# A change to a kernel

A Trainium2 kernel in raw Bass. Each change is traced through the code before it is run; then its result is given, and at the end why.

## The inputs

From the reference program:

~~~python
kernel_name = 'mk_gnn_resnorm_d2_gnn_r16_2f83c0'
~~~

The reference program's inputs, by name, type and shape:

~~~text
x: float32 [2500, 128]
src: int32 [82500]
dst: int32 [82500]
edge_attr_100: float32 [82500, 100]
edge_weight: float32 [82500]
L0_gnn_mlp_w1: float32 [6, 100, 128]
L0_gnn_mlp_b1: float32 [6, 128]
L0_gnn_mlp_w2: float32 [6, 128, 128]
L0_gnn_mlp_b2: float32 [6, 128]
L0_gnn_conv_w1: float32 [6, 128, 128]
L0_gnn_conv_w2: float32 [6, 128, 128]
L0_gnn_conv_b2: float32 [6, 128]
L0_gnn_lin_w: float32 [6, 128, 128]
L0_gnn_lin_b: float32 [6, 128]
L1_gnn_W1: float32 [3, 128, 128]
L1_gnn_b1: float32 [3, 128]
L1_gnn_W2: float32 [3, 128, 128]
L1_gnn_b2: float32 [3, 128]
L1_gnn_eps: float32 [3]
~~~

## The kernel

This version passes the check below. Parts that the changes do not touch are left out, as marked.

~~~python
import concourse.bass as bass
from concourse import mybir
from contextlib import ExitStack
import math
P = 128
N = 2500
E = 82500
F = 128
G = 100
L0 = 6
L1 = 3
TPG = 4
GE = TPG * P
M = 3
U = 168
J = U // M
BLK = 125
BLOCKS = -(-N // BLK)
NP_GROUPS = J
NQ_GROUPS = J * (M - 1)
REAL = -(-E // GE)
# ... lines 22 to 24 left out
assert QT <= NQ_GROUPS * TPG
AS, RS = 4, 7
assert J * (M - 1) % RS == 0 and U % AS == 0 and J % 2 == 0
BG = -(-REAL // L0)
BT = BG * TPG
NG = BG * L0
# ... lines 31 to 34 left out
CLEARS, REC_LOADS, REC_RING = 13, 4, 3
REC_STARTS = [c * RT // REC_LOADS for c in range(REC_LOADS + 1)]
REC_MAX = -(-RT // REC_LOADS)
CLEAR_PARTS = 16
# ... lines 39 to 46 stand in the diff
NP = NCH * CH
START_MAX = N
NCOL = N + WIN
AGG = N + PWIN
NB = NP // P
PAD = 2 * TPG
AHEAD = NCH
LEAD = 4
# ... lines 55 to 61 stand in the diff
RANK_CHUNKS = [(b, min(b + RANK_BLOCKS, BLOCKS)) for b in range(0, BLOCKS, RANK_BLOCKS)]
CUTOFF = 10.0
LN2 = math.log(2.0)
XCLAMP = 40.0
LOG_MAX = 50.0
LN_EPS = 1e-5
EW_W1, EW_W2, EW_N = 0, F, 2 * F
ONES_ROW = 96
G1 = 112
NW_CW2, NW_LIN, NW_NEXT, NW_CB2, NW_LB, NW_N = 0, F, 2 * F, 3 * F, 3 * F + 1, 3 * F + 2
GW_W1, GW_W2, GW_B1, GW_B2, GW_EPS, GW_N = 0, F, 2 * F, 2 * F + 1, 2 * F + 2, 2 * F + 3
# ... lines 73 to 79 stand in the diff
def use_of(u):
    return u // M * (M - 1) + u % M - 1
def group_of(use):
    return use // (M - 1) * M + use % (M - 1) + 1
def added_before(step):
    return sum(not permuted(u) for u in range(step - ADD_LAG))
def gathers_of(g):
    return max(0, min(TPG, QT - g * TPG))
def permuted(u):
    return u % M == 0
def gnn_program(nc, xT_d, srcc_d, dst_d, plan_d, ew_d, attr_d, rec_d, edge_w_d, b2_d, first_w_d, node_w_d, gin_w_d,
# ... lines 91 to 94 left out
    perm_d = nc.dram_tensor("permuted", [PT * P, REC], f32, kind="Internal").ap()
    attrp_d = nc.dram_tensor("attr_permuted", [NP_GROUPS, G1, GE], f32, kind="Internal").ap()
    select_d = nc.dram_tensor("src_select", [NP_GROUPS, P, GE], f32, kind="Internal").ap()
    table_d = [nc.dram_tensor(f"node_table{i}", [NP, F], f32, kind="Internal").ap() for i in range(2)]
    with ExitStack() as ctx:
        def sb(name, shape, dt=f32):
            return ctx.enter_context(nc.sbuf_tensor(name, shape, dt))
        def psum(name, n):
            return [ctx.enter_context(nc.psum_tensor(f"{name}{i}", [P, 512], f32)) for i in range(n)]
        def sem(name):
            return ctx.enter_context(nc.semaphore(name))
# ... lines 106 to 120 left out
        edge_w = sb("edge_w", [P, EW_N])
# ... lines 122 to 124 left out
        node_w = sb("node_w", [P, NW_N])
# ... lines 126 to 136 left out
        shift = sb("shift", [P, 1])
        pshift = sb("pshift", [P, 1])
# ... lines 139 to 141 left out
        span_max = sb("span_max", [P, 1])
        span_i = sb("span_i", [P, 1], i32)
        span_s = sb("span_s", [P, 1], i32)
# ... lines 145 to 151 left out
        ends, ends_all, span = (scratch[:, (4 * TPG + 2 * i) * NG:(4 * TPG + min(2 * i + 2, 5)) * NG] for i in range(3))
# ... lines 153 to 179 left out
        low_hot = sb("low_hot", [P, 2, LOW], bf16)
        pair_hot = sb("pair_hot", [P, 2, NB * WIN], bf16)
        upper, ident_16 = low_hot[:, 0, :], low_hot[:, 1, :]
        dst_hot = sb("dst_hot", [P, 2, TPG, WIN], bf16)
        ones_mat = sb("ones_mat", [P, P], bf16)
# ... lines 185 to 190 left out
        most_edges = sb("most_edges", [P, NCH + 1])
        most_edges_i = sb("most_edges_i", [P, 1], i32)
        buffers = sb("buffers", [P, AS + 2, GE])
        attr = buffers[0:G1, 0:AS]
        select = buffers[:, AS:AS + 2]
# ... lines 196 to 202 left out
        assert spare_at + 2 * RT + BLOCKS + 1 <= 5 * GE + 40
# ... lines 204 to 209 left out
        assert NG + EARLY + PT <= GE and 2 * PT <= GE and RS >= NCH + 2
        win_now = sb("win_now", [P, WIN])
        pwin_now = sb("pwin_now", [P, PWIN])
        xc = sb("xc", [P, 2, GE])
        first_w = xc[:, 1, 0:F]
        ex_msg = sb("ex_msg", [P, 4, GE])
        ex, msg = ex_msg[:, 0:2, :], ex_msg[:, 2:4, :]
        stage_one, step_one = ex[:, 0, :], ex[:, 1, :]
# ... lines 218 to 224 left out
        select_hot = xc[:, :, :].rearrange("p b n -> p (b n)").bitcast(bf16).rearrange("p (b n) -> p b n", b=2)[:, :, 0:GE]
        hot = sb("hot", [P, (M - 1) * TPG, WIN])
        phot = sb("phot", [P, TPG, PWIN])
# ... lines 228 to 240 stand in the diff
        ends_reduced, cosine_done, ready = sem("ends_reduced"), sem("cosine_done"), sem("ready")
        length_set, rec_in, perm_clear = sem("length_set"), slot_sems("rec_in", REC_LOADS), sem("perm_clear")
        buckets_set, rank_sum, rank_used = sem("buckets_set"), sem("rank_sum"), sem("rank_used")
# ... lines 244 to 254 left out
        attr_in, rows_in = slot_sems("attr_in", AS), slot_sems("rows_in", RS)
        select_in, node_rows_in = slot_sems("select_in", 2), sem("node_rows_in")
        src_in = sem("src_in")
        mm1_done, log_done, ssp_done = (slot_sems(s) for s in ("mm1_", "log_", "ssp_"))
        mm2_done, msg_done, agg_done, add_done = (slot_sems(s) for s in
                                                            ("mm2_", "msg_", "agg_", "add_"))
        exp_done = sem("exp_done")
# ... lines 262 to 264 left out
        win_set, count_slices = sem("win_set"), sem("count_slices")
        shift_set = sem("shift_set")
# ... lines 267 to 271 left out
        proj_done, proj_copied = sem("proj_done"), sem("proj_copied")
# ... lines 273 to 276 left out
        x_in, h_kept = sem("x_in"), sem("h_kept")
# ... lines 278 to 303 left out
            def did(self, op):
                op.then_inc(self.sem, 1)
                self.n += 1
            def sync(self):
                self.eng.wait_ge(self.sem, self.n)
        class Uses:
# ... lines 310 to 322 left out
            def wait(self, sems, u):
                self.eng.wait_ge(sems[u % M], self.value(u))
            def wait_part(self, t, u):
                self.eng.wait_ge(part_added[t], self.value(u))
            def wait_step(self, sem, u):
                self.eng.wait_ge(sem, self.reg(U, u + 1))
# ... lines 329 to 332 left out
            def wait_attr(self, u):
                self.eng.wait_ge(attr_in[u % AS], self.reg(U // AS, u // AS + 1, 16))
            def wait_select(self, u):
                self.eng.wait_ge(select_in[u // M % 2], self.reg(J // 2, u // M // 2 + 1, 16))
        def wait_rows(eng, done, u):
# ... lines 338 to 342 left out
            eng.wait_ge(rows_in[use % RS], eng.snap(done * (each - absent[0]) + landed))
# ... lines 344 to 360 left out
        def _(sp):
# ... lines 362 to 373 left out
            sp.dma_start(node_w[:, :], node_w_d[0]).then_inc(node_w_in, 16)
# ... lines 375 to 379 left out
            for c in range(REC_LOADS):
                first, end = REC_STARTS[c], REC_STARTS[c + 1]
                if c >= REC_RING:
                    wait_scattered(sp, c - REC_RING)
                sp.dma_start(rec[:, c % REC_RING, 0:end - first, :], rec_d[:, first:end, :]).then_inc(rec_in[c], 16)
# ... lines 385 to 387 left out
            def store_turned(g):
                sp.wait_ge(perm_kept, g + 1)
                sp.dma_start(attrp_d[g], kept_attr[g % KEEP][0:G1, :]).then_inc(perm_stored[g % KEEP], 16)
# ... lines 391 to 402 left out
            K = load_passes(sp)
            def node_rows(half, rows_stored, rows_used):
                sp.wait_ge(table_in, rows_stored)
                sp.wait_ge(mm2_done[(U - 1) % M], rows_used)
                sp.dma_start(table.rearrange("p (b f) -> p b f", f=F), table_blocks[half]).then_inc(node_rows_in, 16)
            def edge_loads(layer):
                half = sp.snap(layer & 1)
                with sp.Fori(0, K) as k:
                    uses = Uses(sp, layer * K + k).ready(-4, 0, 4)
                    for u in range(U):
# ... lines 413 to 420 left out
                        uses.wait(mm1_done, u - AS)
                        if permuted(u):
                            g = u // M
                            sp.dma_start(attr[:, u % AS, :], attrp_d[g]
                                         ).then_inc(attr_in[u % AS], 16)
                            uses.wait(mm2_done, u - 2 * M)
# ... lines 427 to 429 left out
                        else:
                            g = use_of(u)
                            sp.dma_start(attr[:, u % AS, :], attr_d[g]
                                         ).then_inc(attr_in[u % AS], 16)
            with sp.Fori(0, L0) as layer:
                edge_loads(layer)
                with sp.If(layer < L0 - 1):
                    sp.wait_ge(add_done[(U - 1) % M], (layer + 1) * (K * J) + PRIME)
                    edge_weights(layer + 1)
            sp.wait_ge(add_done[(U - 1) % M], L0 * (K * J) + PRIME)
            sp.dma_start(xT, xT_d).then_inc(x_in, 16)
            sp.wait_ge(node_w_in, 16 * (L0 + 1))
            sp.wait_ge(proj_done, (L0 + 1) * NCH)
# ... lines 443 to 447 left out
        def _(pool):
# ... lines 449 to 451 left out
            pool.memset(ones_mat[:, :], 1.0).then_inc(consts_set, 1)
# ... lines 453 to 486 left out
            K = load_passes(pool)
            def gather(layer, half, pair):
                pool.wait_ge(table_in, layer * (16 * NCH) + 16 * NCH)
                pool.sem_inc(gate, 1)
                with pool.Fori(0, K) as k:
                    uses = Uses(pool, layer * K + k)
                    def gather_uses(first, last):
                        for use in range(first, last):
                            uses.wait(msg_done, group_of(use - RS))
# ... lines 496 to 507 left out
            with pool.If(most > COUNT_MAX):
                each = load_each_passes(pool)
                with pool.Fori(0, L1) as g:
                    pool.wait_ge(table_in, g * (16 * NCH) + (L0 + 2) * (16 * NCH))
# ... lines 512 to 523 left out
        def _(pe):
# ... lines 525 to 528 left out
            def project(d, c, m, copied):
                pe.wait_ge(proj_copied, copied)
# ... lines 531 to 540 left out
            for i in range(2 * len(RANK_CHUNKS)):
                first, end = RANK_CHUNKS[i % len(RANK_CHUNKS)]
                if i >= len(ps_rank):
                    pe.wait_ge(rank_used, i + 1 - len(ps_rank))
# ... lines 545 to 561 left out
            K = load_passes(pe)
            def select_rows(uses, u, layer):
# ... lines 564 to 568 left out
                for t in range(TPG):
                    mm = pe.matmul(ps_g[:, t * F:(t + 1) * F], select[:, u // M % 2, t * P:(t + 1) * P],
                                   table[:, bass.ds(starts[t], F)], start=True, stop=True)
                mm.then_inc(select_done, 1)
            def second_product(uses, u, layer):
                if permuted(u):
                    select_rows(uses, u, layer)
                uses.wait(ssp_done, u)
                uses.wait(seeded, u)
                for t in range(TPG):
                    mm = pe.matmul(ps_w[u % 2][:, t * F:(t + 1) * F], hid[:, u % 2, t * P:(t + 1) * P],
                                   edge_w[:, EW_W2:EW_W2 + F], start=False, stop=(t == TPG - 1), skip_group_check=True)
                mm.then_inc(mm2_done[u % M], 1)
            def aggregate(uses, u):
                uses.wait(msg_done, u)
                if u % M == 1:
                    uses.wait_permuted(hot_done, u)
                uses.wait(add_done, u - 1)
                for t in range(TPG):
                    if permuted(u):
                        mm = pe.matmul(ps_a[:, t * PWIN:(t + 1) * PWIN], msg[:, u % 2, t * F:(t + 1) * F], phot[:, t, :],
                                       start=True, stop=True)
                    else:
                        mm = pe.matmul(ps_a[:, 0:WIN], msg[:, u % 2, t * F:(t + 1) * F], hot[:, (u % M - 1) * TPG + t, :],
                                       start=(t == 0), stop=(t == TPG - 1))
                mm.then_inc(agg_done[u % M], 1)
            def count_tile(uses, q):
                j, t = q // TPG, q % TPG
# ... lines 597 to 607 stand in the diff
                pe.matmul(ps_t[0], node_w[:, NW_CW2:NW_CW2 + F], aggT[:, bass.ds(start, CH)],
# ... lines 609 to 618 stand in the diff
                mm.then_inc(proj_done, 1)
            def prime(layer):
                pe.wait_ge(edge_w_in, layer * 32 + 32)
                pe.wait_ge(b1_set, layer + 1)
                pe.wait_ge(h_kept, layer * NCH + 1)
                for j in range(2):
                    for t in range(TPG):
                        mm = pe.matmul(ps_w[j][:, t * F:(t + 1) * F], ones_row[:, :], b2_row[:, :], start=(t == 0),
                                       stop=(t == TPG - 1), skip_group_check=True)
                mm.then_inc(primed, 1)
            def keep_turning(n):
                for i in range(n):
                    pe.matmul(ps_g[:, 0:GE], ones_mat[:, :], still[:, :].broadcast_to([P, GE]), start=True, stop=True)
            def late_chunks(layer, first):
                pe.wait_ge(picked_done, (layer + 1) * (K * J) + PRIME)
                pe.wait_ge(node_w_in, layer * 16 + 16)
                pe.wait_ge(add_done[(U - 1) % M], (layer + 1) * (K * J) + PRIME)
                for c in range(first, NCH + 2):
                    if c < NCH:
                        if c >= first + 2:
                            pe.wait_ge(n_ssp, layer * NCH + c - 1)
                        pe.matmul(ps_h[c % 2][:, :], node_w[:, NW_CW2:NW_CW2 + F], col(aggT, c),
# ... lines 641 to 644 left out
                    if first <= d < NCH:
# ... lines 646 to 648 left out
                        pe.matmul(ps_w[d % 2][:, :], node_w[:, NW_LIN:NW_LIN + F], hid[:, d % 2, :],
                                  start=True, stop=True).then_inc(n_prod2, 1)
                    d = c - 2
                    if d >= first:
                        pe.wait_ge(h_done, layer * NCH + d + 1)
                        project(d, d, node_w[:, NW_NEXT:NW_NEXT + F], layer * NCH + NCH + d + 1)
            pe.wait_ge(early_set, 1)
            with pe.Fori(0, L0) as layer:
                prime(layer)
                with pe.Fori(0, K) as k:
                    uses = Uses(pe, layer * K + k).ready(-1, -5)
                    for i in range(U):
# ... lines 661 to 671 stand in the diff
                        if i - 3 in EARLY_STEP:
                            with pe.If(early_step > 0):
# ... lines 674 to 681 stand in the diff
                                pe.wait_ge(node_w_in, layer * 16 + 16)
                                uses.wait(add_done, i - 1 - ADD_LAG)
                                uses.wait_count(count_added, counted_until(i) - 1)
                                chunk_prod1(pe.snap(early * CH - CH), layer * NCH + early)
                        if i - 2 in EARLY_STEP:
# ... lines 687 to 696 stand in the diff
                    late_chunks(layer, 0)
            def centre(r, c):
                pe.wait_ge(h_done, (r * L1 + L0) * NCH - (NCH - 1 - c) * r)
                if c >= len(ps_dev):
                    pe.wait_ge(ln_done, r * NCH + c + 1 - len(ps_dev))
                pe.matmul(ps_dev[c % len(ps_dev)], centring, col(hT, c), start=True, stop=False)
                pe.matmul(ps_dev[c % len(ps_dev)], centring, col(xT, c), start=False, stop=True).then_inc(ln_dev, 1)
            def variance(r, c):
                pe.wait_ge(ln_sq, r * NCH + c + 1)
                if r:
                    pe.wait_ge(h_done, (r * L1 + L0) * NCH)
                if c >= 2:
                    pe.wait_ge(ln_done, r * NCH + c - 1)
                pe.matmul(ps_w[c % 2][:, :], mean_mat[:, :], lg[:, c % 2, :], start=True, stop=True).then_inc(ln_var, 1)
            def sum_counts(c):
                if c >= 2:
                    pe.wait_ge(total_seen, c - 1)
                pe.matmul(ps_turn[c % 2][:, 0:nodes_in(c)], ones_mat[:, :], counts[:, NB, c * CH:c * CH + nodes_in(c)],
# ... lines 715 to 729 left out
            pe.wait_ge(proj_copied, (L0 + 1) * NCH + 2)
            layer_norm(0)
            def gin_prod1(g, c):
                pe.wait_ge(z_done, g * NCH + c + 1)
                if c >= 2:
                    pe.wait_ge(n_act, (g + L0) * NCH + c - 1)
                pe.matmul(ps_h[c % 2][:, :], gin_w[:, GW_W1:GW_W1 + F], xc[:, c % 2, :],
                          start=True, stop=True).then_inc(n_prod1, 1)
            def gin_prod2(g, c):
                pe.wait_ge(n_act, (g + L0) * NCH + c + 1)
                if c >= 2:
                    pe.wait_ge(h_done, (g + L0) * NCH + c - 1)
                pe.matmul(ps_w[c % 2][:, :], gin_w[:, GW_W2:GW_W2 + F], hid[:, c % 2, :],
                          start=True, stop=True).then_inc(n_prod2, 1)
            def turn(g, c):
# ... lines 745 to 762 left out
            with pe.If(most > COUNT_MAX):
                each = load_each_passes(pe)
                with pe.Fori(0, L1) as g:
                    for c in range(NCH):
                        pe.wait_ge(ln_done, NCH)
                        pe.wait_ge(h_done, g * NCH + L0 * NCH)
# ... lines 769 to 782 left out
            with pe.Else():
# ... lines 784 to 787 left out
                with pe.Fori(0, L1) as g:
                    early, late = range(0, NB - CH // P), range(NB - CH // P, NB)
                    sums(g, 0, 0, early)
                    pe.wait_ge(h_done, (g + L0) * NCH)
# ... lines 792 to 796 left out
                    for c in range(1, NCH + 1):
# ... lines 798 to 805 left out
                        if c < NCH:
                            sums(g, c, 2, range(NB // 2))
                            pe.wait_ge(h_done, (g + L0) * NCH + c)
# ... lines 809 to 821 left out
        def _(act):
            act.preload_act_table_set("natural_log_exp_and_others")
            act.sem_inc(proj_copied, 2)
            for s in log_done + seeded + [picked_done]:
                act.sem_inc(s, PRIME)
            def store(rows_of_chunk, c, copies, half):
                def to(table):
                    act.wait_ge(proj_copied, copies + 2)
# ... lines 830 to 838 left out
            def project(table, d, c, half):
                act.wait_ge(proj_done, table * NCH + d + 1)
                act.copy(stage[:, c, :], ps_t[d % 2]).then_inc(proj_copied, 1)
# ... lines 842 to 850 left out
            for g in range(NP_GROUPS):
# ... lines 852 to 855 left out
                act.copy(kept_select[g % KEEP], ps_w[g % 2][:, :]).then_inc(perm_kept, 1)
            K = load_passes(act)
            def chunk_softplus(done):
                act.wait_ge(n_clamp, done)
                act.activation(step_one, step_one, ACT.Exp).then_inc(n_exp, 1)
                act.wait_ge(n_exp, done)
                act.activation(step_one, step_one, ACT.Ln, bias=half_col[:, :], scale=0.5).then_inc(n_act, 1)
            def chunk_store(c, done, half):
                act.wait_ge(proj_done, done + NCH)
                act.wait_ge(table_in, (done + (NCH - 1)) * 16)
                act.copy(stage_one, ps_t[0]).then_inc(proj_copied, 1)
                store(stage_one, c, done + NCH, half)
            def keep_picked(uses, v):
                uses.wait_permuted(select_done, v)
                uses.wait(msg_done, v - M)
                act.copy(picked, ps_g[:, :]).then_inc(picked_done, 1)
            def seed(uses, v):
                uses.wait(msg_done, v - 2)
                act.copy(ps_w[v % 2][:, :].rearrange("p (t f) -> p t f", f=F),
                         seed_rows[:, :].unsqueeze(1).broadcast_to([P, TPG, F])).then_inc(seeded[v % M], 1)
            def late_chunks(layer, first, next_half):
                for c in range(first, NCH + 2):
                    if c < NCH:
                        act.wait_ge(n_clamp, layer * NCH + c + 1)
                        act.activation(xc[:, c % 2, :], xc[:, c % 2, :], ACT.Exp).then_inc(n_exp, 1)
                        act.wait_ge(n_exp, layer * NCH + c + 1)
                        act.activation(lg[:, c % 2, :], xc[:, c % 2, :], ACT.Ln, bias=half_col[:, :], scale=0.5
# ... lines 883 to 886 left out
            with act.Fori(0, L0) as layer:
                next_half = act.snap((layer + 1) & 1)
                act.wait_ge(primed, layer + 1)
                act.copy(seed_rows[:, :], ps_w[0][:, 0:F]).then_inc(seed_kept, 1)
                act.wait_ge(seed_kept, layer + 1)
                with act.Fori(0, K) as k:
                    uses = Uses(act, layer * K + k)
                    uses.ready(-1, -5)
                    for u in range(U):
# ... lines 896 to 899 left out
                                chunk_softplus(layer * NCH + load_early(act, EARLY_STEP.index(u - 1), 1))
                        if u - 3 in EARLY_STEP:
                            with act.If(early_step > 0):
# ... lines 903 to 918 stand in the diff
                    late_chunks(layer, 0, next_half)
                act.wait_ge(proj_done, layer * NCH + 2 * NCH)
                act.wait_ge(h_kept, layer * NCH + NCH + 1)
                act.dma_start(node_w[:, :], node_w_d[bass.ds(layer + 1, 1)].rearrange("a p t -> (a p) t")
                              ).then_inc(node_w_in, 16)
            act.wait_ge(table_in, (L0 + 1) * NCH * 16)
            def layer_norm(r):
                for c in range(NCH + 3):
                    if c < NCH:
# ... lines 928 to 930 left out
                        act.activation(lg[:, c % 2, :], ps_dev[c % len(ps_dev)], ACT.Square).then_inc(ln_sq, 1)
                    if 1 <= c <= NCH:
# ... lines 933 to 936 left out
                        act.activation(ex[:, d % 2, :], ps_w[d % 2][:, :], ACT.Ln, bias=eps_col[:, :]
                                       ).then_inc(ln_log, 1)
                        act.wait_ge(ln_log, r * NCH + d + 1)
                        act.activation(ex[:, d % 2, :], ex[:, d % 2, :], ACT.Exp, scale=-0.5).then_inc(ln_inv, 1)
# ... lines 941 to 944 left out
            def gin_relu(g, c):
                act.wait_ge(n_prod1, (g + L0) * NCH + c + 1)
                if c >= 2:
                    act.wait_ge(n_prod2, (g + L0) * NCH + c - 1)
                act.activation(hid[:, c % 2, :], ps_h[c % 2][:, :], ACT.Relu,
                               bias=gin_w[:, GW_B1:GW_B1 + 1]).then_inc(n_act, 1)
            def keep_turned(g, c):
# ... lines 952 to 954 left out
                act.copy(stage[:, c, :], ps_turn[c % 2][:, :]).then_inc(staged, 1)
# ... lines 956 to 966 left out
            with act.Else():
                for c in range(NCH - 1):
                    keep_turned(0, c)
                with act.Fori(0, L1) as g:
                    for c in range(NCH + 1):
                        if c == NCH - 1:
                            act.wait_ge(turned, g * NCH + NCH)
                            act.copy(stage[:, c, :], ps_turn[c % 2][:, :]).then_inc(staged, 1)
# ... lines 975 to 994 left out
            for c in range(NCH):
                act.wait_ge(out_prod, c + 1)
                act.copy(stage[:, c, :], ps_turn[c % 2][:, :]).then_inc(out_copied, 1)
# ... lines 998 to 1005 left out
            act.wait_ge(out_done, 16 * (NCH + (1 if N % P else 0)))
        @block.vector
        def _(dve):
# ... lines 1009 to 1014 left out
            dve.sem_inc(h_kept, 1)
# ... lines 1016 to 1025 left out
            dve.tensor_scalar(ends[:, 0, :], base_f[:, :], -1.0, None, ALU.mult).then_inc(ends_set, 1)
# ... lines 1027 to 1110 left out
            steps.did(dve.tensor_tensor(cut[:, :], cut[:, :], len_raw, ALU.mult))
            steps.sync()
            for c in range(REC_LOADS):
                first, end = REC_STARTS[c], REC_STARTS[c + 1]
                part = rec[:, c % REC_RING, 0:end - first, :]
                dve.wait_ge(rec_in[c], 16)
                steps.did(dve.scalar_tensor_tensor(out=part[:, :, COL_LOCAL], in0=block_f[:, first:end],
                                                   scalar=-float(BLK), in1=src_f[:, first:end], op0=ALU.mult, op1=ALU.add))
                steps.did(dve.tensor_scalar(part[:, :, COL_DST], dst_f[:, QT + first:QT + end], 1.0, None, ALU.add))
                steps.did(dve.tensor_copy(part[:, :, COL_CUT], cut[:, QT + first:QT + end]))
# ... lines 1121 to 1133 left out
            steps.did(dve.tensor_scalar(block_i[:, PAD:PAD + PT], tile_block[32:64, :], float(F), None, ALU.mult))
# ... lines 1135 to 1138 left out
            steps.did(dve.tensor_scalar(src_part, src_all[:, :], LOW.bit_length() - 1, None, ALU.arith_shift_right))
            steps.sync()
            steps.did(dve.tensor_scalar(src_pair[:, :], src_part, float(WIN), 1.0, ALU.mult, ALU.add))
            dve.wait_ge(ends_reduced, 1)
            steps.did(dve.tensor_scalar(base_f[:, :], ends_all[:, 0, :], -1.0, None, ALU.mult))
            steps.did(dve.tensor_tensor(span, ends_all[:, 0, :], ends_all[:, 1, :], ALU.add))
# ... lines 1145 to 1156 stand in the diff
                                               op0=ALU.is_ge, op1=ALU.mult))
            steps.did(dve.tensor_tensor(grouped, grouped, base_f[:, :].unsqueeze(2).broadcast_to([P, NG, TPG]),
                                        ALU.subtract))
            prepare_edge_weights(0)
# ... lines 1161 to 1174 left out
            steps.did(dve.tensor_scalar(pbase_f, dst_read, -1.0, float(FAR), ALU.mult, ALU.add))
            steps.sync()
            dve.scalar_tensor_tensor(out=pends[:, PT:2 * PT], in0=dst_read, scalar=0.0, in1=pbase_f,
                                     op0=ALU.is_gt, op1=ALU.mult).then_inc(pends_set, 1)
            dve.wait_ge(pends_reduced, 1)
            steps.did(dve.tensor_scalar(pbase_f, pends_all[:, PT:2 * PT], -1.0, float(FAR - 1), ALU.mult, ALU.add))
# ... lines 1181 to 1187 left out
            steps.did(dve.tensor_scalar(pspan_i[:, :], pspan_max[:, :], -float(FAR), None, ALU.add))
            steps.did(dve.scalar_tensor_tensor(out=sorted_dst[:, :], in0=pspan_max[:, :], scalar=float(FAR + PWIN),
# ... lines 1190 to 1203 left out
            K = load_passes(dve)
# ... lines 1205 to 1216 left out
            def weigh(uses, u):
                uses.wait_permuted(hot_equal, u)
                dve.tensor_tensor(hot[:, :, :], hot[:, :, :], windows_of(cut, use_of(u % U) * TPG, (M - 1) * TPG)[1],
                                  ALU.mult).then_inc(hot_done, 1)
            def add_window(uses, u):
                if permuted(u):
                    starts = load_starts(mybir.EngineType.DVE, pbase_i, u // M * TPG + PAD, START_MAX)
                    uses.wait(agg_done, u)
                    uses.wait(add_done, u - 1)
                    for t in range(TPG):
                        window = aggT[:, bass.ds(starts[t], PWIN)]
                        if t:
                            uses.wait_part(t - 1, u)
                        dve.tensor_tensor(window, window, ps_a[:, t * PWIN:(t + 1) * PWIN], ALU.add
                                          ).then_inc(part_added[t] if t < TPG - 1 else add_done[u % M], 1)
                else:
                    start = load_start(mybir.EngineType.DVE, base_i, use_of(u) + LEAD, START_MAX)
                    window = aggT[:, bass.ds(start, WIN)]
                    uses.wait(agg_done, u)
                    uses.wait(add_done, u - 1)
                    dve.tensor_tensor(window, window, ps_a[:, 0:WIN], ALU.add).then_inc(add_done[u % M], 1)
            def message(uses, turn, u):
                match(u)
                uses.wait(mm2_done, u)
                if permuted(u):
                    uses.wait_permuted(picked_done, u)
                    gathered = picked
                else:
                    wait_rows(dve, turn, u)
                    gathered = rows[:, use_of(u) % RS, :]
                dve.tensor_tensor(msg[:, u % 2, :], ps_w[u % 2][:, :], gathered, ALU.mult).then_inc(msg_done[u % M], 1)
                if u % M == 1:
# ... lines 1249 to 1257 stand in the diff
                dve.tensor_scalar(pwin_now[:, :], iota[:, 0:PWIN], pshift[:, :], None, ALU.add).then_inc(win_set, 1)
                dve.tensor_scalar(pbase_i[:, PAD:PAD + PT], pbase_kept, pshift[96:128, :], float(START_MAX), ALU.add,
                                  ALU.min).then_inc(win_set, 1)
                dve.tensor_scalar(shift[:, :], shift[:, :], float(WIN), None, ALU.add).then_inc(win_set, 1)
            def window_ready(turn):
                dve.wait_ge(win_set, turn * 6 + 6)
            def count_slices_now(b, n):
# ... lines 1265 to 1271 left out
                dve.tensor_scalar(below, rel_in, float(WIN), None, ALU.is_lt).then_inc(count_slices, 1)
                dve.tensor_tensor(pair_count[:, :], pair_count[:, :], rel_in, ALU.add).then_inc(count_slices, 1)
                dve.wait_ge(count_slices, n * 8 + 6)
                dve.scalar_tensor_tensor(out=inside, in0=rel_in, scalar=0.0, in1=below, op0=ALU.is_ge, op1=ALU.mult
                                         ).then_inc(count_slices, 1)
                dve.wait_ge(count_slices, n * 8 + 7)
                dve.tensor_tensor(pair_count[:, :], pair_count[:, :], inside, ALU.mult).then_inc(count_slices, 1)
                dve.wait_ge(count_slices, n * 8 + 8)
            def count_hot(uses, q):
                before = q - 2
                uses.wait_count(tile_counted[before % TPG], before // TPG)
                if q % TPG == 0:
                    win, dst = windows_of(rel_count, q, TPG)
                    dve.tensor_tensor(dst_hot[:, q // TPG % 2, :, :], win, dst, ALU.is_equal)
                dve.tensor_scalar(low_hot[:, q % 2, :], iota[:, 0:LOW], low_count[:, q:q + 1], None, ALU.is_equal)
                dve.tensor_scalar(pair_hot[:, q % 2, :], iota[:, 1:NB * WIN + 1], pair_count[:, q:q + 1], None,
                                  ALU.is_equal).then_inc(tile_hot[q % TPG], 1)
            def add_counts(uses, j, b):
                start = load_start(mybir.EngineType.DVE, base_i, b * BG + (j + LEAD), START_MAX)
                window = counts[:, :, bass.ds(start, WIN)]
                uses.wait_count(tile_counted[TPG - 1], j)
                uses.wait_count(count_added, j - 1)
                dve.tensor_tensor(window, window, ps_c.rearrange("p (b w) -> p b w", w=WIN), ALU.add
                                  ).then_inc(count_added, 1)
            def chunk_clamp(done):
                dve.wait_ge(n_prod1, done)
                dve.tensor_scalar(step_one, ps_t[0], node_w[:, NW_CB2:NW_CB2 + 1], XCLAMP, ALU.add, ALU.min
                                  ).then_inc(n_clamp, 1)
            def chunk_ssp(done):
                dve.wait_ge(n_act, done)
                dve.scalar_tensor_tensor(out=step_one, in0=ps_t[0], scalar=cb2_ln2[:, :],
                                         in1=step_one, op0=ALU.add, op1=ALU.max).then_inc(n_ssp, 1)
            def chunk_h(start, done):
# ... lines 1305 to 1311 stand in the diff
                with dve.If(layer < L0 - 1):
                    prepare_edge_weights(layer + 1)
            def late_chunks(layer, first):
                for c in range(first, NCH + 2):
                    if c < NCH:
                        dve.wait_ge(n_prod1, layer * NCH + c + 1)
                        dve.tensor_scalar(xc[:, c % 2, :], ps_h[c % 2][:, :], node_w[:, NW_CB2:NW_CB2 + 1],
                                          XCLAMP, ALU.add, ALU.min).then_inc(n_clamp, 1)
                    if first + 1 <= c <= NCH:
                        d = c - 1
                        dve.wait_ge(n_act, layer * NCH + d + 1)
                        dve.scalar_tensor_tensor(out=hid[:, d % 2, :], in0=ps_h[d % 2][:, :], scalar=cb2_ln2[:, :],
                                                 in1=lg[:, d % 2, :], op0=ALU.add, op1=ALU.max).then_inc(n_ssp, 1)
                    if c >= first + 2:
# ... lines 1326 to 1328 left out
                        dve.scalar_tensor_tensor(out=h, in0=ps_w[d % 2][:, :], scalar=node_w[:, NW_LB:NW_LB + 1], in1=h,
                                                 op0=ALU.add, op1=ALU.add).then_inc(h_done, 1)
                dve.sem_inc(h_kept, NCH - first)
            with dve.Fori(0, L0) as layer:
                dve.wait_ge(node_w_in, layer * 16 + 16)
                dve.tensor_scalar(cb2_ln2[:, :], node_w[:, NW_CB2:NW_CB2 + 1], -LN2, None, ALU.add
                                  ).then_inc(cb2_set, 1)
                clear_shift(layer)
# ... lines 1337 to 1343 stand in the diff
                    uses.ready(-1, -5)
                    turn = layer * K + k
                    counted = layer
# ... lines 1347 to 1360 stand in the diff
                                chunk_clamp(layer * NCH + load_early(dve, EARLY_STEP.index(i), 1))
                        if i - 1 in EARLY_STEP:
                            with dve.If(early_step > 0):
# ... lines 1364 to 1371 left out
                        for q in tiles_at(i):
                            count_hot(uses, q)
                        for q in tiles_at(i - 2):
# ... lines 1375 to 1384 stand in the diff
                    late_chunks(layer, 0)
                after_edges(layer)
                with dve.If(layer < L0 - 1):
                    dve.memset(aggT[:, :], 0.0).then_inc(agg_clear, 1)
            def layer_norm(r):
                for d in range(NCH):
                    dve.wait_ge(ln_inv, r * NCH + d + 1)
                    y, v, step = ex[:, d % 2, :], ps_w[d % 2][:, :], xc[:, d % 2, :]
                    for n, (out, in0, scalar, op, other) in enumerate((
                            (step, v, LN_EPS, ALU.add, y),
                            (step, step, -0.5, ALU.mult, y),
# ... lines 1396 to 1398 left out
                        dve.scalar_tensor_tensor(out=out, in0=in0, scalar=scalar, in1=other, op0=op, op1=ALU.mult
                                                 ).then_inc(ln_newton, 1)
                    dve.wait_ge(ln_newton, (r * NCH + d) * 3 + 3)
                    dve.tensor_tensor(col(hT, d), ps_dev[d % len(ps_dev)], step, ALU.mult).then_inc(ln_done, 1)
            dve.tensor_tensor(centring, ident, mean_mat[:, :], ALU.subtract).then_inc(centring_set, 1)
            for c in range(NCH):
                dve.wait_ge(total_summed, c + 1)
                dve.tensor_reduce(most_edges[:, c:c + 1], ps_turn[c % 2][:, 0:nodes_in(c)], AX.X, ALU.max
                                  ).then_inc(total_seen, 1)
# ... lines 1408 to 1414 stand in the diff
                dve.wait_ge(gin_w_in, g * 16 + 16)
                dve.tensor_scalar(eps1[:, :], gin_w[:, GW_EPS:GW_EPS + 1], 1.0, None, ALU.add).then_inc(eps1_set, 1)
            def gin_z(g, c):
                dve.wait_ge(eps1_set, g + 1)
                dve.wait_ge(agg_in, g * NCH + c + 3)
                if c >= 2:
                    dve.wait_ge(n_prod1, (g + L0) * NCH + c - 1)
                dve.scalar_tensor_tensor(out=xc[:, c % 2, :], in0=col(hT, c), scalar=eps1[:, :],
                                         in1=col(aggT, c), op0=ALU.mult, op1=ALU.add).then_inc(z_done, 1)
            def gin_h(g, c):
                dve.wait_ge(n_prod2, (g + L0) * NCH + c + 1)
                dve.tensor_scalar(col(hT, c), ps_w[c % 2][:, :], gin_w[:, GW_B2:GW_B2 + 1], None, ALU.add
                                  ).then_inc(h_done, 1)
            most = load_most_edges(dve)
            with dve.If(most > COUNT_MAX):
                each = load_each_passes(dve)
                with dve.Fori(0, L1) as g:
                    set_eps1(g)
                    dve.memset(aggT[:, :], 0.0).then_inc(agg_clear, 1)
                    clear_shift(g + L0)
# ... lines 1435 to 1441 stand in the diff
                            start = dve.value_load(base_i[0:1, bass.ds((t >> 2) + LEAD, 1)], min_val=0, max_val=START_MAX)
                            window_ready(L0 * K + g * each + k)
                            dve.wait_ge(each_add, n + 1)
# ... lines 1445 to 1448 left out
                            window = aggT[:, bass.ds(start, WIN)]
                            dve.wait_ge(each_agg, n + 1)
                            dve.tensor_tensor(window, window, ps_a[:, 0:WIN], ALU.add).then_inc(each_add, 1)
# ... lines 1452 to 1456 left out
                    dve.wait_ge(h_done, (g + L0 + 1) * NCH)
                    dve.sem_inc(gin_w_free, 1)
            with dve.Else():
                with dve.Fori(0, L1) as g:
# ... lines 1461 to 1473 left out
                    dve.wait_ge(h_done, (g + L0 + 1) * NCH)
                    dve.sem_inc(gin_w_free, 1)
            layer_norm(1)
def kernel(x, src, dst, edge_attr_100, edge_weight, L0_gnn_mlp_w1, L0_gnn_mlp_b1, L0_gnn_mlp_w2, L0_gnn_mlp_b2,
# ... lines 1478 to 1492 left out
    attr = padded(arr(edge_attr_100), REAL * GE)
    attr = np.concatenate([attr[:, :ONES_ROW], np.ones((REAL * GE, 1), np.float32), attr[:, ONES_ROW:],
                           np.zeros((REAL * GE, G1 - G - 1), np.float32)], axis=1)
    rec = np.ascontiguousarray(attr[QT * P:(QT + RT) * P, :REC].reshape(RT, P, REC).transpose(1, 0, 2))
    attr = np.ascontiguousarray(attr[:NQ_GROUPS * GE].reshape(NQ_GROUPS, GE, G1).transpose(0, 2, 1))
# ... lines 1498 to 1505 left out
    edge_w = np.concatenate([w1, arr(L0_gnn_mlp_w2)], axis=2)
    first_w = np.ascontiguousarray(arr(L0_gnn_conv_w1)[0])
    next_w = np.roll(arr(L0_gnn_conv_w1), -1, axis=0)
    edge_w = np.concatenate([edge_w, edge_w[:1]])
    b2_row = np.ascontiguousarray(arr(L0_gnn_mlp_b2)[:, None, :])
    b2_row = np.concatenate([b2_row, b2_row[:1]])
    node_w = np.concatenate([arr(L0_gnn_conv_w2), arr(L0_gnn_lin_w), next_w, arr(L0_gnn_conv_b2)[:, :, None],
                             arr(L0_gnn_lin_b)[:, :, None]], axis=2)
    node_w = np.concatenate([node_w, node_w[:1]])
# ... lines 1515 to 1529 left out
~~~

## The check

Each version is built for the chip and then run in the instruction-level simulator with its race detector on. The run must end, and the outputs must be finite and agree with the reference within bounds. A version can fail by a data race, a semaphore race, a deadlock, NaN or inf, wrong values, a read of memory that it has not written, or a refusal by the build. The simulator fills memory that was never written with NaN and refuses most reads of bytes that still belong to an earlier tile.

## Change 1, to the kernel above

~~~diff
--- before.py
+++ after.py
@@ -39,8 +39,10 @@
 KEEP = 4
 READ = 5
 COL_LOCAL, COL_DST, COL_CUT = 101, 102, 103
-WIN, PWIN = 32, 128
+WIN, PWIN, ONES = 24, 128, 32
 KMAX = N // WIN + 1
+WIN_MUL, WIN_SHIFT = 2731, 16
+assert all(span * WIN_MUL >> WIN_SHIFT == span // WIN for span in range(N + 1))
 FILL_CHUNK, FILL_FIRST = 4, 14
 CH = 512
 NCH = -(-N // CH)
@@ -55,7 +57,7 @@
 PRIME = 4
 EARLY_STEP = [72, 120, 159]
 EARLY = len(EARLY_STEP)
-ADD_LAG = 6
+ADD_LAG = 7
 COUNT_MAX = 255
 LOW = P
 RANK_BLOCKS = 2
@@ -73,7 +75,7 @@
 def count_steps():
     bounds, steps = [1] + EARLY_STEP, []
     for first, end in zip(bounds, EARLY_STEP):
-        steps += [first + 3 + 5 * j + t for j in range((end - first - 5) // 5) for t in range(TPG)]
+        steps += [first + 3 + 4 * j + t for j in range((end - first - 5) // 4) for t in (0, 0, 1, 2)]
     return steps[:BT]
 COUNT_STEP = count_steps()
 assert len(COUNT_STEP) == BT
@@ -228,13 +230,13 @@
         in_window = phot[:, :, :].rearrange("p t w -> p (t w)")[:, 0:3 * BT].rearrange("p (j q) -> p j q", j=3)
         lo = ex_msg[:, :, :].rearrange("p b n -> p (b n)").bitcast(bf16)[:, 0:NP]
         hi, mid, lo = parts = [hi_mid[:, 0, :], hi_mid[:, 1, :], lo]
-        ps_h, ps_w, (ps_a, ps_g) = (psum(name, 2) for name in ("ps_h", "ps_w", "ps_a"))
+        ps_h, ps_w, (ps_a, ps_g) = (psum(name, n) for name, n in (("ps_h", 3), ("ps_w", 2), ("ps_a", 2)))
         ps_turn = [ps_a, ps_g]
-        ps_rank = ps_h + ps_w + ps_turn
-        ps_pair = ctx.enter_context(nc.psum_tensor("ps_pair", [P, 1024], f32))
-        ps_t = [ps_pair[:, 0:512], ps_pair[:, 512:1024]]
+        ps_rank = ps_h[0:2] + ps_w + ps_turn
+        ps_pair = ctx.enter_context(nc.psum_tensor("ps_pair", [P, 512], f32))
+        ps_t = [ps_pair[:, :], ps_h[2][:, :]]
         ps_c = ps_pair[:, 0:(NB + 1) * WIN]
-        ps_dev = [t[:, :] for t in ps_h] + ps_t
+        ps_dev = [t[:, :] for t in ps_h[0:2]] + ps_t
         dst_in, first_in, plan_in, consts_in, consts_set = (sem(s) for s in
             ("dst_in", "first_in", "plan_in", "consts_in", "consts_set"))
         pre, ends_set, bases_set = sem("pre"), sem("ends_set"), sem("bases_set")
@@ -597,11 +599,9 @@
                 uses.wait_count(tile_hot[t], j)
                 if t == 0:
                     uses.wait_count(count_added, j - 1)
-                for first in range(0, NB * WIN, 512):
-                    end = min(first + 512, NB * WIN)
-                    pe.matmul(ps_c[:, first:end], low_hot[:, q % 2, :], pair_hot[:, q % 2, first:end],
-                              start=(t == 0), stop=(t == TPG - 1), skip_group_check=True)
-                pe.matmul(ps_c[t * WIN:(t + 1) * WIN, NB * WIN:(NB + 1) * WIN], ones_mat[:, 0:WIN], dst_hot[:, j % 2, t, :],
+                pe.matmul(ps_c[:, 0:NB * WIN], low_hot[:, q % 2, :], pair_hot[:, q % 2, :],
+                          start=(t == 0), stop=(t == TPG - 1), skip_group_check=True)
+                pe.matmul(ps_c[t * ONES:(t + 1) * ONES, NB * WIN:(NB + 1) * WIN], ones_mat[:, 0:ONES], dst_hot[:, j % 2, t, :],
                           start=False, stop=(t == TPG - 1), skip_group_check=True).then_inc(tile_counted[t], 1)
             def chunk_prod1(start, done):
                 pe.wait_ge(proj_copied, done + (NCH + 1))
@@ -609,10 +609,11 @@
                           start=True, stop=True).then_inc(n_prod1, 1)
             def chunk_prod2(done):
                 pe.wait_ge(n_ssp, done)
-                pe.matmul(ps_t[1], node_w[:, NW_LIN:NW_LIN + F], step_one, start=True, stop=True
+                pe.matmul(ps_t[0], node_w[:, NW_LIN:NW_LIN + F], step_one, start=True, stop=True
                           ).then_inc(n_prod2, 1)
             def chunk_project(done):
                 pe.wait_ge(h_done, done)
+                pe.wait_ge(h_kept, done + 1)
                 for j in range(CH // P):
                     mm = pe.matmul(ps_t[0][:, j * P:(j + 1) * P], step_one[:, j * P:(j + 1) * P],
                                    node_w[:, NW_NEXT:NW_NEXT + F], start=True, stop=True)
@@ -661,11 +662,13 @@
                         if i in EARLY_STEP:
                             early_step = load_early(pe, EARLY_STEP.index(i))
                         uses.wait_attr(i)
-                        uses.wait(ssp_done, i - 2)
-                        pe.matmul(ps_h[i % 2][:, :], edge_w[0:G1, EW_W1:EW_W1 + F], attr[:, i % AS, :],
+                        if i == 2:
+                            pe.wait_ge(proj_copied, layer * NCH + (NCH + 2))
+                        uses.wait(ssp_done, i - 3)
+                        pe.matmul(ps_h[i % 3][:, :], edge_w[0:G1, EW_W1:EW_W1 + F], attr[:, i % AS, :],
                                   start=True, stop=True).then_inc(mm1_done[i % M], 1)
-                        if i >= 2:
-                            second_product(uses, i - 2, layer)
+                        if i >= 3:
+                            second_product(uses, i - 3, layer)
                         elif i == 1:
                             with pe.If(k < 1):
                                 keep_turning(FILL_FIRST)
@@ -674,8 +677,8 @@
                                 chunk_project(layer * NCH + load_early(pe, EARLY_STEP.index(i - 3), 1))
                         for q in tiles_at(i - 1):
                             count_tile(uses, q)
-                        if i >= 4:
-                            aggregate(uses, i - 4)
+                        if i >= 5:
+                            aggregate(uses, i - 5)
                         if i in EARLY_STEP:
                             with pe.If(early_step > 0):
                                 early = load_early(pe, EARLY_STEP.index(i), 1)
@@ -687,10 +690,10 @@
                             with pe.If(early_step > 0):
                                 chunk_prod2(layer * NCH + load_early(pe, EARLY_STEP.index(i - 2), 1))
                     uses = Uses(pe, layer * K + k)
-                    for i in range(U, U + 4):
-                        if i - 2 < U:
-                            second_product(uses, i - 2, layer)
-                        aggregate(uses, i - 4)
+                    for i in range(U, U + 5):
+                        if i - 3 < U:
+                            second_product(uses, i - 3, layer)
+                        aggregate(uses, i - 5)
                 with pe.If(load_early(pe, EARLY - 1) > 0):
                     late_chunks(layer, EARLY)
                 with pe.Else():
@@ -903,16 +906,21 @@
                                 early = load_early(act, EARLY_STEP.index(u - 3), 1)
                                 chunk_store(act.snap(early - 1), layer * NCH + early, next_half)
                         uses.wait(mm1_done, u)
-                        act.activation(xc[:, u % 2, :], ps_h[u % 2][:, :], ACT.Exp).then_inc(exp_done, 1)
+                        uses.wait(ssp_done, u - 2)
+                        act.activation(xc[:, u % 2, :], ps_h[u % 3][:, :], ACT.Exp).then_inc(exp_done, 1)
                         uses.wait_step(exp_done, u)
                         act.activation(xc[:, u % 2, :], xc[:, u % 2, :], ACT.Ln, bias=half_col[:, :]
                                        ).then_inc(log_done[u % M], 1)
-                        if u >= 2 and permuted(u - 2):
-                            keep_picked(uses, u - 2)
-                        if u >= 1:
-                            seed(uses, u - 1)
+                        if u >= 3 and permuted(u - 3):
+                            keep_picked(uses, u - 3)
+                        if u >= 2:
+                            seed(uses, u - 2)
                     uses = Uses(act, layer * K + k)
-                    seed(uses, U - 1)
+                    for u in range(U, U + 3):
+                        if permuted(u - 3):
+                            keep_picked(uses, u - 3)
+                        if u - 2 < U:
+                            seed(uses, u - 2)
                 with act.If(load_early(act, EARLY - 1) > 0):
                     late_chunks(layer, EARLY, next_half)
                 with act.Else():
@@ -1145,12 +1153,12 @@
             steps.sync()
             steps.did(dve.tensor_reduce(span_max[:, :], span, AX.X, ALU.max))
             steps.sync()
-            steps.did(dve.tensor_copy(span_i[:, :], span_max[:, :]))
+            steps.did(dve.tensor_scalar(span_i[:, :], span_max[:, :], float(WIN_MUL), None, ALU.mult))
             dve.wait_ge(plan_in, 16)
             steps.did(dve.tensor_tensor(plan[:, 0:NG], base_f[:, :], plan[:, 0:NG], ALU.subtract))
             steps.did(dve.tensor_scalar(sorted_dst[:, :], span_max[:, :], float(WIN), None, ALU.is_lt))
             steps.sync()
-            steps.did(dve.tensor_scalar(span_s[:, :], span_i[:, :], WIN.bit_length() - 1, None, ALU.arith_shift_right))
+            steps.did(dve.tensor_scalar(span_s[:, :], span_i[:, :], WIN_SHIFT, None, ALU.arith_shift_right))
             steps.did(dve.tensor_reduce(slack[:, :], plan[:, 0:NG], AX.X, ALU.min))
             steps.sync()
             steps.did(dve.scalar_tensor_tensor(out=sorted_dst[:, :], in0=slack[:, :], scalar=0.0, in1=sorted_dst[:, :],
@@ -1249,9 +1257,10 @@
                     weigh(uses, u)
             def clear_shift(layer):
                 dve.memset(shift[:, :], 0.0).then_inc(shift_set, 1)
+                dve.memset(pshift[:, :], -float(PWIN)).then_inc(shift_set, 1)
             def window_starts(turn):
                 dve.tensor_scalar(win_now[:, :], iota[:, 0:WIN], shift[:, :], None, ALU.add).then_inc(win_set, 1)
-                dve.tensor_scalar(pshift[:, :], shift[:, :], float(PWIN // WIN), None, ALU.mult).then_inc(win_set, 1)
+                dve.tensor_scalar(pshift[:, :], pshift[:, :], float(PWIN), None, ALU.add).then_inc(win_set, 1)
                 dve.tensor_scalar(base_i[:, LEAD:LEAD + NG], base_f[64:96, :], shift[64:96, :], float(START_MAX), ALU.add, ALU.min
                                   ).then_inc(win_set, 1)
                 dve.wait_ge(win_set, turn * 6 + 3)
@@ -1305,7 +1314,7 @@
                 dve.wait_ge(n_prod2, done)
                 dve.wait_ge(h_kept, done)
                 for out, signal in ((step_one, h_done), (hT[:, bass.ds(start, CH)], h_kept)):
-                    dve.scalar_tensor_tensor(out=out, in0=ps_t[1], scalar=node_w[:, NW_LB:NW_LB + 1],
+                    dve.scalar_tensor_tensor(out=out, in0=ps_t[0], scalar=node_w[:, NW_LB:NW_LB + 1],
                                              in1=hT[:, bass.ds(start, CH)], op0=ALU.add, op1=ALU.add
                                              ).then_inc(signal, 1)
             def after_edges(layer):
@@ -1337,7 +1346,7 @@
                 with dve.Fori(0, K) as k:
                     dve.wait_ge(cb2_set, layer + 1)
                     dve.wait_ge(agg_clear, layer + 1)
-                    dve.wait_ge(shift_set, layer + 1)
+                    dve.wait_ge(shift_set, layer * 2 + 2)
                     window_starts(layer * K + k)
                     n = dve.snap(layer * K + k)
                     uses = Uses(dve, n)
@@ -1347,14 +1356,14 @@
                     for i in range(U):
                         if i in EARLY_STEP:
                             early_step = load_early(dve, EARLY_STEP.index(i))
-                        if i >= 5:
-                            add_window(uses, i - 5)
-                        if i >= 3:
-                            message(uses, turn, i - 3)
+                        if i >= 6:
+                            add_window(uses, i - 6)
+                        if i >= 4:
+                            message(uses, turn, i - 4)
                         uses.wait(log_done, i)
                         uses.wait(mm2_done, i - 2)
                         dve.scalar_tensor_tensor(out=hid[:, i % 2, :], in0=xc[:, i % 2, :], scalar=LOG_MAX,
-                                                 in1=ps_h[i % 2][:, :], op0=ALU.min, op1=ALU.max
+                                                 in1=ps_h[i % 3][:, :], op0=ALU.min, op1=ALU.max
                                                  ).then_inc(ssp_done[i % M], 1)
                         if i in EARLY_STEP:
                             with dve.If(early_step > 0):
@@ -1375,10 +1384,10 @@
                             if q % TPG == TPG - 1:
                                 add_counts(uses, q // TPG, counted)
                     uses = Uses(dve, layer * K + k)
-                    for i in range(U, U + 5):
-                        add_window(uses, i - 5)
-                        if i - 3 < U:
-                            message(uses, turn, i - 3)
+                    for i in range(U, U + 6):
+                        add_window(uses, i - 6)
+                        if i - 4 < U:
+                            message(uses, turn, i - 4)
                 with dve.If(load_early(dve, EARLY - 1) > 0):
                     late_chunks(layer, EARLY)
                 with dve.Else():
@@ -1408,7 +1417,7 @@
             dve.wait_ge(total_seen, NCH)
             steps.did(dve.tensor_reduce(most_edges[:, NCH:NCH + 1], most_edges[:, 0:NCH], AX.X, ALU.max))
             steps.sync()
-            dve.tensor_scalar(most_edges_i[:, :], most_edges[:, NCH:NCH + 1], 1.0 / WIN, float(COUNT_MAX + 1), ALU.mult,
+            dve.tensor_scalar(most_edges_i[:, :], most_edges[:, NCH:NCH + 1], 1.0 / ONES, float(COUNT_MAX + 1), ALU.mult,
                               ALU.min).then_inc(counts_ready, 1)
             layer_norm(0)
             def set_eps1(g):
@@ -1435,7 +1444,7 @@
                     with dve.Fori(0, each) as k:
                         dve.wait_ge(eps1_set, g + 1)
                         dve.wait_ge(agg_clear, g + (L0 + 1))
-                        dve.wait_ge(shift_set, g + (L0 + 1))
+                        dve.wait_ge(shift_set, g * 2 + (L0 + 1) * 2)
                         window_starts(L0 * K + g * each + k)
                         with dve.Fori(0, EACH) as t:
                             n = dve.snap(g * (each * EACH) + k * EACH + t)
~~~

### Trace

1. The hunks, in order.
 - Constants: `WIN` 32→24, `ONES = 32` added, `WIN_MUL, WIN_SHIFT` added, `ADD_LAG` 6→7.
 - `count_steps`: stride 5→4, two tiles share a step.
 - PSUM: `ps_h` has 3 tensors, `ps_pair` is 512 wide, `ps_t[1]` aliases `ps_h[2]`.
 - `count_tile`: one pair product, `ONES` rows for the degree product.
 - `chunk_prod2` and `chunk_h` move to `ps_t[0]`; `chunk_project` also waits on `h_kept`.
 - PE: `ps_h[i % 3]`, `ssp_done` at i-3, a `proj_copied` wait at i == 2, second product at lag 3, aggregate at lag 5.
 - ACT: new `ssp_done` wait, picked at lag 3, seed at lag 2, tail of three trips.
 - DVE: span division by multiply and shift, `pshift` kept in place, `shift_set` counted by twos, add at lag 6, message at lag 4, scale 1/`ONES`.

2. PSUM space. 3 + 2 + 2 + 1 = 8 tensors of 512 fp32, so 8 banks of 2 KiB: exactly full. N = 2500 gives NCH = 5, NP = 2560, NB = 20. `ps_c` is 21·24 = 504 columns, and the pair product is 480 columns, inside one bank. It fits.

3. Does one `start=True` serve both count products? The Trainium skill's PSUM page says the first matmul clears written bits over the whole bank in the quadrants it writes. Tile t=0 writes all 128 partitions, so columns 480:504 are clear; each degree product lands on partitions 32t..32t+31 once and overwrites. The later pair products have no start and accumulate. `ONES = 32` keeps partition starts 0, 32, 64, 96 legal. The 32 equal rows per tile are undone by `1.0 / ONES`. Right.

4. Span division. 2500·2731 = 6,827,500 is below 2^24, so the fp32 product is exact; the excess of 2731 over 65536/24 is 1/3, giving 0.0127 at 2500, under 1/24. The assert covers 0..N. The integer shift by 16 then gives span // 24.

5. `pshift`. `clear_shift` sets -128; the first `window_starts` adds 128 to give 0, then 128, 256, matching the old 4·32·k. The memset is waited: layer 0 needs 2, layer 5 needs 12; in the fallback loop g=0 needs 14 = 2·(6+1). In-place reads follow `win_set` turn·6+3, and the next turn is after `window_ready`. The six increments per turn are unchanged. Closed.

6. Ring `ps_h` of 3. mm1(i) waits `ssp_done` i-3, the DVE reader of that bank; that ssp waited `log_done`, hence the ACT Exp read too. U = 168 is divisible by 3, so u=0 of the next pass reuses the bank of u=165, the one waited for. The offset -3 falls in the same group of M as -1, which `ready(-1, -5)` names.
 Ring `xc` of 2 lost the cover that mm1 gave it. Does Exp(u) overwrite an unread xc(u-2)? The added `uses.wait(ssp_done, u - 2)` stops it.

7. `ps_h[2]` as `ps_t[1]`. Projections of odd d write it and ACT copies it out. Before mm1(2), PE waits `proj_copied` ≥ layer·NCH+NCH+2: layer 0 needs 7 = 2 + 5 copies, layer 1 needs 12. That is the full count with no early copies of the new layer, so every copy has finished. In the other direction, `late_chunks` waits for `add_done` of u=167, after the last ssp on DVE. `ps_dev[3]` is the same tensor; PE waits (L0+1)·NCH+2 before the first norm. Nothing open.

8. Chunk path on the one bank. prod1 writes `ps_t[0]`, clamp and ssp read it, prod2 waits `n_ssp`, `chunk_h` reads twice, signalling `h_done` and `h_kept`. Could project overwrite before the second read? For done = 1, `h_kept` starts at 1 and becomes 2 = done+1, which PE now waits for. ACT's copy must end before counting resumes: EARLY 72 has chunk_store at ACT 75, before Exp(75). The tile_hot for count step 75 follows ssp(75), which needs `log_done`(75), and `store` waits for `proj_copied` first. Ordered.

9. Counting. BT = 27·4 = 108. Sections give (72-1-5)//4 = 16, (120-72-5)//4 = 10 and (159-120-5)//4 = 8 groups, 136 steps, cut to 108. First group: steps 4,4,5,6; group 15: 64,64,65,66; then 75..; the last, group 26, at 123..125.
 Two tiles in one step need both `q % 2` buffers: q=4 and q=5 at DVE step 8 wait for q=2, 3, which PE counts at 6 and 7. q=2 at DVE 5 waits for q=0, counted at PE 5 after second_product(2), whose inputs are older. `add_counts`(0) comes at DVE 8 and PE counts q=4 at 9 after `count_added`. `tiles_at` and `counted_until` are left out; the plural loop fits repeated steps, no more can be said.

10. Deadlock, middle trip i = 72. ssp(72) waits mm2(70), at PE 73. PE 72 before it needs msg(67) from DVE 71, add(66) from DVE 72 ahead of ssp, and chunk_prod1's add(64) and counts, all older. Seed(70) on ACT 72 needs msg(68) at DVE 72, ahead of ssp. Prod2 at PE 74 needs chunk_ssp at DVE 73, whose ssp needs mm2(71), early in PE 74. `chunk_h` call lines are left out; ACT 75 must store before Exp(75), so a call after ssp(75) would have hung the passing version. An earlier trip, 74, needs only mm2(72), which PE 75 issues before project. No cycle.

11. Other rings. message(i-4) overwrites msg of i-6, whose aggregate add_window(i-6) just waited for; `hot` and `phot` keep that same distance of two. seed(v) waits msg(v-2) on `ps_w`; hid(i) waits mm2(i-2). picked(v) waits msg(v-3). `ADD_LAG` 7: PE waits add(i-8), DVE step i-2, and `added_before` counts u < i-7, the same set.

12. Tails. PE: products 165..167 and aggregates 163..167. ACT: picked 165, seeds 166 and 167. DVE: adds 162..167, messages 164..167. Main loops end at 164, 162, 164 (picked 162), 165, 161 and 163 respectively, so nothing is missed or done twice. Seed(166) waits msg(164) in DVE's first tail trip, whose mm2(164) was at PE 167.

13. Weighing. No fault follows from the printed lines. The riskiest new access is mm1(2) into `ps_h[2]`, which doubles as the odd projection bank; `pe.wait_ge(proj_copied, layer * NCH + (NCH + 2))` closes it. What remains is left-out code that might depend on the old widths, such as the width of `iota`. The forecast is a pass.

Verdict before the run: it passes the check (chance of passing: 80 in 100).

### Result

The version passed the check.

## Why change 1 passed

A near version failed with a data race:

~~~text
RaceCondition: Single-core race (core 0)
WRITE(xc) without proper synchronization with prior op READ(xc) which is DVE instruction #462, but this WRITE is only synchronized with DVE instructions through #452.
Prior Instruction I-15648 : DVE TensorScalarPtr wait:S[mm2_1]>=R[DVE_tmp_15645] out=[dt.float32@hid_set:[[1536, 128], [1, 512]]] in=[dt.float32@xc_set:[[1024, 128], [1, 512]], 50, dt.float32@ps_h0_set:[[512, 128], [1, 512]]] op0=AluOpType.min reverse0=False op1=AluOpType.max reverse1=False apply_transpose=False is_tensor_scalar_addr=False is_scalar_tensor_tensor=True is_tensor_tensor_scan=False negate_second_output=False  update:S[ssp_0]++1
[cut]
~~~

From that version to this one:

~~~diff
--- before.py
+++ after.py
@@ -907,4 +907,5 @@
                                 chunk_store(act.snap(early - 1), layer * NCH + early, next_half)
                         uses.wait(mm1_done, u)
+                        uses.wait(ssp_done, u - 2)
                         act.activation(xc[:, u % 2, :], ps_h[u % 3][:, :], ACT.Exp).then_inc(exp_done, 1)
                         uses.wait_step(exp_done, u)
~~~

The easiest break is the two-slot ring `xc[:, u % 2, :]`. ACT's Exp(u) overwrites the slot that DVE's `scalar_tensor_tensor` for step u-2 reads as `in0=xc[:, i % 2, :]`.

The old code needed no wait of its own. PE ran `uses.wait(ssp_done, i - 2)` before the first product, and Exp(u) waits `mm1_done`, so the order reached ACT through PE. With three `ps_h` banks PE waits only `uses.wait(ssp_done, i - 3)`, and the inherited order stops one step short. The added `uses.wait(ssp_done, u - 2)` before the Exp restores it.

The near version differs only by lacking that line. Its message reports a WRITE of `xc` ordered with DVE through #452, while the reader is #462: a DVE op with `min` then `max`, inputs `xc` and `ps_h0`, output `hid`, update `S[ssp_0]++1`. That is the softplus step for a u divisible by 3. The part of the message shown does not print the writer. The one line that removes the fault stands before the Exp and waits for exactly this step, so the writer is ACT's write of that slot two steps later, the Exp first.

The rule, from the message, is that a write by one engine needs a semaphore ordering it after another engine's earlier read. The Trainium skill's overview agrees: engines run in parallel and synchronize only through semaphores. A chip run of either version is not run.

The trace in hindsight. The forecast was right. Step 6 decided it: it saw that `xc` "lost the cover that mm1 gave it" and closed the question with the line that the near version lacks. Step 13 ranks mm1(2) into `ps_h[2]` as riskiest, while the run evidence falls on `xc`; the `proj_copied` wait that it quotes does hold, 7 in layer 0 and 12 in layer 1.

Left-out lines carry part of step 6 (`Uses`), step 8 (the rest of `store`), step 9 (`tiles_at`, `counted_until`), step 10 (where `chunk_h` is called) and step 11 (`match`, for `hot` and `phot`). The pass settles those doubts and the `iota` width of step 13 for the simulator only.

To carry over. When one ring gets deeper and its wait moves back a step, list every shallower ring whose reuse was ordered only through that wait, and check that each has its own wait at its own depth.
